# Group-normalised causal multi-head attention with residual over 32 images of 256 channels

A Trainium2 kernel in Tile, and a series of changes to it. Each change is traced through the code, then its result is given.

For each of 32 images the kernel normalises 32 channel groups, projects q, k and v on the tensor engine, and runs causal attention for 8 heads over 1024 positions, adding the input at the end. The main path is one unrolled schedule of 12 visits per image: at each step `scores` multiplies a `full` and a `half` piece of keys and queries into PSUM, the scalar engine takes `Exp`, GpSimd masks the diagonal, and `values` accumulates the products of the visit before. Work hung on a step in `at` runs between that step's `scores` and `values`, and work in `after` runs behind them. Tile orders the engines, while `bank_free` orders the four `half` products, which share the two PSUM banks of `short`. The exponentials are taken without a maximum, so `check_sums` records whether every row sum lies in range, and `shifted` recomputes everything if one does not.

## The reference

~~~python
import numpy as np
import jax
import jax.numpy as jnp
def _softmax(x, axis=-1):
    return jax.nn.softmax(x, axis=axis)
def _gelu(x):
    return jax.nn.gelu(x, approximate=True)
def _silu(x):
    return jax.nn.silu(x)
def _sigmoid(x):
    return jax.nn.sigmoid(x)
def _layernorm(x, axis=-1, eps=1e-5):
    m = jnp.mean(x, axis=axis, keepdims=True)
    v = jnp.var(x, axis=axis, keepdims=True)
    return (x - m) / jnp.sqrt(v + eps)
def _scatter_add(tgt, idx, src, axis=0):
    return tgt.at[idx].add(src)
def _segment_sum(src, seg, n):
    return jax.ops.segment_sum(src, seg, n)
kernel_name = 'mk_conv_preact_d1_conv_nchw256_8b64b0'
def setup_inputs(seed: int = 0):
    np.random.seed(seed)
    _w = jnp.asarray
    def _rec_inputs():
        import jax
        import jax.numpy as jnp
        _gk = jax.random.key(seed)
        x = 7.22e-05 + 1 * jax.random.normal(jax.random.fold_in(_gk, 1), (32, 256, 32, 32), jnp.float32)
        return x
    x = _rec_inputs()
    def _L0_conv_setup():
        import jax, jax.numpy as jnp
        import numpy as np
        N_HEADS = 8
        EMBED_C = 256
        OUT_C = 256
        MASK_CENTER = True
        def _to_multihead(t):
            B, C, S = t.shape
            return jnp.transpose(t.reshape(B, N_HEADS, C // N_HEADS, S), (0, 1, 3, 2))
        key = jax.random.key(seed)
        ks = jax.random.split(key, 5)
        B, C, H, W = (32, 256, 32, 32)
        x = jax.random.normal(ks[0], (B, C, H, W), dtype=jnp.float32)
        s = 1.0 / np.sqrt(C)
        q_w = jax.random.normal(ks[1], (EMBED_C, C), dtype=jnp.float32) * s
        q_b = jax.random.normal(ks[2], (EMBED_C,), dtype=jnp.float32) * s
        kv_w = jax.random.normal(ks[3], (EMBED_C + OUT_C, C), dtype=jnp.float32) * s
        kv_b = jax.random.normal(ks[4], (EMBED_C + OUT_C,), dtype=jnp.float32) * s
        return {'x': x, 'q_w': q_w, 'q_b': q_b, 'kv_w': kv_w, 'kv_b': kv_b}
    _L0_conv_all = _L0_conv_setup()
    _L0_conv_in = {k: v for k, v in _L0_conv_all.items() if k in ('q_w', 'q_b', 'kv_w', 'kv_b', )}
    del _L0_conv_all
    return {
        "x": x,
        "L0_conv_q_w": _L0_conv_in["q_w"],
        "L0_conv_q_b": _L0_conv_in["q_b"],
        "L0_conv_kv_w": _L0_conv_in["kv_w"],
        "L0_conv_kv_b": _L0_conv_in["kv_b"],
    }
def reference(x, L0_conv_q_w, L0_conv_q_b, L0_conv_kv_w, L0_conv_kv_b):
    import jax
    import jax.numpy as jnp
    def _L0_conv_ref(x, q_w, q_b, kv_w, kv_b):
        import jax, jax.numpy as jnp
        import numpy as np
        N_HEADS = 8
        EMBED_C = 256
        OUT_C = 256
        MASK_CENTER = True
        def _to_multihead(t):
            B, C, S = t.shape
            return jnp.transpose(t.reshape(B, N_HEADS, C // N_HEADS, S), (0, 1, 3, 2))
        B, C, H, W = x.shape
        S = H * W
        xf = x.reshape(B, C, S)
        q = jnp.einsum('oc,bcs->bos', q_w, xf) + q_b[None, :, None]
        kv = jnp.einsum('oc,bcs->bos', kv_w, xf) + kv_b[None, :, None]
        k, v = (kv[:, :EMBED_C], kv[:, EMBED_C:])
        q = _to_multihead(q)
        k = _to_multihead(k)
        v = _to_multihead(v)
        dk = k.shape[-1]
        mask = jnp.tril(jnp.ones((S, S), dtype=x.dtype), -int(MASK_CENTER))
        scores = jnp.einsum('bhqd,bhkd->bhqk', q, k) / jnp.sqrt(jnp.asarray(dk, x.dtype))
        scores = jnp.where(mask == 0, jnp.asarray(-10000.0, x.dtype), scores)
        attn = jax.nn.softmax(scores, axis=-1)
        attn = jnp.where(mask == 0, jnp.asarray(0.0, x.dtype), attn)
        out = jnp.einsum('bhqk,bhkd->bhqd', attn, v)
        out = jnp.transpose(out, (0, 1, 3, 2)).reshape(B, OUT_C, H, W)
        return out
    def _gn(v, G=32, eps=1e-5):
        B_, C_, H_, W_ = v.shape
        g = v.reshape(B_, G, C_ // G, H_, W_)
        m = jnp.mean(g, axis=(2, 3, 4), keepdims=True)
        s = jnp.var(g, axis=(2, 3, 4), keepdims=True)
        return ((g - m) / jnp.sqrt(s + eps)).reshape(v.shape)
    def _ln_c(v, eps=1e-6):
        m = jnp.mean(v, axis=1, keepdims=True)
        s = jnp.var(v, axis=1, keepdims=True)
        return (v - m) / jnp.sqrt(s + eps)
    def _ln_t(v, eps=1e-5):
        m = jnp.mean(v, axis=-1, keepdims=True)
        s = jnp.var(v, axis=-1, keepdims=True)
        return (v - m) / jnp.sqrt(s + eps)
    def _to_tokens(v):
        B_, C_, H_, W_ = v.shape
        return v.reshape(B_, C_, H_ * W_).transpose(0, 2, 1)
    def _from_tokens(t, like):
        B_, C_, H_, W_ = like.shape
        return t.transpose(0, 2, 1).reshape(B_, C_, H_, W_)
    x = x + _L0_conv_ref(_gn(x), L0_conv_q_w, L0_conv_q_b, L0_conv_kv_w, L0_conv_kv_b)
    return x
~~~

## The kernel

This version passes the check below.

~~~python
import math
from contextlib import ExitStack
import concourse.bass as bass
import concourse.tile as tile
from concourse import mybir
from concourse.masks import make_identity
from concourse._compat import with_exitstack
F32 = mybir.dt.float32
I32 = mybir.dt.int32
AF = mybir.ActivationFunctionType
ALU = mybir.AluOpType
AX = mybir.AxisListType
ENG = mybir.EngineType
PSUM = bass.MemoryType.PSUM
P = 128
HD = 32
CPG = 8
HALF = 512
MASKED = -10000.0
LOWEST = -1.0e30
SUM_MIN = 1.0e-20
SUM_MAX = 1.0e20
HALFBANK = HALF // 2
ROW = 64
@with_exitstack
def tile_norm_attention_residual(
    ctx: ExitStack,
    tc: tile.TileContext,
    x: bass.AP,
    q_w: bass.AP,
    q_b: bass.AP,
    kv_w: bass.AP,
    kv_b: bass.AP,
    out: bass.AP,
):
    nc = tc.nc
    B, C, H, W = x.shape
    S = H * W
    NG = C // P
    NB = S // P
    NH = S // HALF
    BPH = HALF // P
    SCALE = 1.0 / math.sqrt(HD)
    const = ctx.enter_context(tc.tile_pool(name="const", bufs=1))
    x_in = x.rearrange("b (g p) h w -> b p g (h w)", p=P)
    x_out = out.rearrange("b (g p) h w -> b p g (h w)", p=P)
    ident = const.tile([P, P], F32, name="ident")
    make_identity(nc, ident)
    ones = const.tile([P, 1], F32, name="ones")
    nc.gpsimd.memset(ones, 1.0)
    power = const.tile([P, NG], F32, name="power")
    nc.gpsimd.memset(power, -0.5)
    pick = const.tile([P, HD], F32, name="pick")
    nc.gpsimd.memset(pick, 1.0)
    avg = const.tile([P, P // CPG, CPG], F32, name="avg")
    nc.gpsimd.memset(avg, 1.0 / CPG)
    nc.gpsimd.affine_select(
        out=avg, in_=avg, pattern=[[-CPG, P // CPG], [0, CPG]],
        compare_op=ALU.is_ge, fill=0.0, base=0, channel_multiplier=1,
    )
    nc.gpsimd.affine_select(
        out=avg, in_=avg, pattern=[[CPG, P // CPG], [0, CPG]],
        compare_op=ALU.is_ge, fill=0.0, base=CPG - 1, channel_multiplier=-1,
    )
    avg = avg.rearrange("p a b -> p (a b)")
    in_range = const.tile([P, ROW], F32, name="in_range")
    nc.gpsimd.memset(in_range, 1.0)
    eps = const.tile([P, 1], F32, name="eps")
    nc.gpsimd.memset(eps, 1e-5)
    wT = const.tile([P, NG, 3 * C], F32, name="wT")
    qk_bias = const.tile([P, 2, NG], F32, name="qk_bias")
    v_bias_col = const.tile([P, NG], F32, name="v_bias_col")
    v_bias = const.tile([P, C], F32, name="v_bias")
    def load_weights():
        with tc.tile_pool(name="wload", bufs=3) as wload, tc.tile_pool(name="ps_w", bufs=2, space=PSUM) as ps_w:
            wns = [wload.tile([P, NG, C], F32, tag="wn", name=f"wn_{n}") for n in range(3)]
            for wn, w in zip(wns, (q_w, kv_w[0:C], kv_w[C : 2 * C])):
                nc.scalar.dma_start(out=wn, in_=w.rearrange("(o p) c -> p o c", p=P))
            nc.scalar.dma_start(out=qk_bias[:, 0, :], in_=q_b.rearrange("(g p) -> p g", p=P))
            nc.scalar.dma_start(out=qk_bias[:, 1, :], in_=kv_b[0:C].rearrange("(g p) -> p g", p=P))
            nc.scalar.dma_start(out=v_bias_col, in_=kv_b[C : 2 * C].rearrange("(g p) -> p g", p=P))
            nc.scalar.dma_start(out=v_bias, in_=kv_b[C : 2 * C].rearrange("(o c) -> o c", o=1).broadcast_to([P, C]))
            nc.gpsimd.tensor_scalar_mul(qk_bias[:, 0, :], qk_bias[:, 0, :], SCALE)
            for n, wn in enumerate(wns):
                for cc in range(NG):
                    pt = ps_w.tile([P, C], F32, tag="pt", name=f"wt_{n}_{cc}")
                    for o in range(NG):
                        nc.tensor.transpose(pt[:, o * P : (o + 1) * P], wn[:, o, cc * P : (cc + 1) * P], ident)
                    nc.scalar.copy(wT[:, cc, n * C : (n + 1) * C], pt)
    def unshifted():
        live = {}
        bank_free = tc.alloc_semaphore("bank_free")
        xpool = tc.alloc_tile_pool(name="xpool", bufs=4)
        def load(b):
            live["x", b] = xpool.tile([P, NG, S], F32, tag="x", name=f"x_{b}")
            for g in range(NG):
                nc.sync.dma_start(out=live["x", b][:, g, :], in_=x_in[b, :, g, :])
        for b in range(min(2, B)):
            load(b)
        load_weights()
        work = tc.alloc_tile_pool(name="work", bufs=2)
        qkpool = tc.alloc_tile_pool(name="qkpool", bufs=3)
        epool = tc.alloc_tile_pool(name="epool", bufs=3)
        small = tc.alloc_tile_pool(name="small", bufs=2)
        dram = tc.alloc_tile_pool(name="dram", bufs=2, space=bass.MemoryType.DRAM)
        ps_s = tc.alloc_tile_pool(name="ps_s", bufs=3, space=PSUM)
        ps_o = tc.alloc_tile_pool(name="ps_o", bufs=1, space=PSUM)
        ps_m = tc.alloc_tile_pool(name="ps_m", bufs=1, space=PSUM)
        pools = [xpool, work, qkpool, epool, small, dram, ps_s, ps_o, ps_m]
        def misc(name):
            return ps_m.tile([P, HALF], F32, tag="misc", name=name)
        def product(out, lhsT, rhs, start=True, stop=True):
            for c in range(P // HD):
                part = slice(HD * c, HD * (c + 1))
                nc.tensor.matmul(
                    out[part], lhsT=lhsT[:, part], rhs=rhs, start=start, stop=stop, skip_group_check=True
                )
        def norm_channels(b, g):
            if g == 0:
                live["mv", b] = small.tile([P, NG, 2], F32, tag="mv", name=f"mv_{b}")
            st = small.tile([P, NH, 6], F32, tag="st", name=f"st_{b}_{g}")
            for c in range(NH):
                nc.vector.bn_stats(st[:, c, :], live["x", b][:, g, c * HALF : (c + 1) * HALF])
            nc.vector.bn_aggr(live["mv", b][:, g, :], st)
        def norm_mean(b):
            mv = live["mv", b]
            pm = misc(f"pm_{b}")
            product(pm[:, :NG], avg, mv[:, :, 0])
            mean = small.tile([P, NG], F32, tag="mean", name=f"mean_{b}")
            nc.scalar.copy(mean, pm[:, :NG])
            live["mean", b] = mean
        def norm_deviation(b):
            mv, mean = live["mv", b], live["mean", b]
            dev = small.tile([P, NG], F32, tag="dev", name=f"dev_{b}")
            nc.vector.tensor_sub(dev, mv[:, :, 0], mean)
            nc.vector.tensor_mul(dev, dev, dev)
            nc.vector.tensor_add(dev, dev, mv[:, :, 1])
            live["dev", b] = dev
        def norm_variance(b):
            pv = misc(f"pv_{b}")
            product(pv[:, :NG], avg, live.pop(("dev", b)))
            rstd = small.tile([P, NG], F32, tag="rstd", name=f"rstd_{b}")
            nc.scalar.activation(rstd, pv[:, :NG], AF.Identity, bias=eps)
            live["rstd", b] = rstd
        def norm_rstd(b):
            nc.gpsimd.tensor_tensor(live["rstd", b], live["rstd", b], power, ALU.pow)
        def norm_apply(b, cols):
            if cols.start == 0:
                live["xn", b] = work.tile([P, NG, S], F32, tag="xn", name=f"xn_{b}")
            mean, rstd = live["mean", b], live["rstd", b]
            for g in range(NG):
                nc.vector.tensor_scalar(
                    live["xn", b][:, g, cols], live["x", b][:, g, cols],
                    mean[:, g : g + 1], rstd[:, g : g + 1], ALU.subtract, ALU.mult,
                )
        def project_qk(b, g, n, hf):
            key = ("qk"[n], b, g)
            if hf == 0:
                live[key] = qkpool.tile([P, S], F32, tag="qk"[n], name=f"{'qk'[n]}_{b}_{g}")
            cols = slice(hf * HALF, (hf + 1) * HALF)
            pp = misc(f"pp_{b}_{g}_{n}_{hf}")
            for cc in range(NG):
                product(
                    pp, wT[:, cc, n * C + g * P : n * C + (g + 1) * P], live["xn", b][:, cc, cols],
                    start=cc == 0, stop=cc == NG - 1,
                )
            nc.scalar.activation(
                live[key][:, cols], pp, AF.Identity, bias=qk_bias[:, n, g : g + 1], scale=(SCALE, 1.0)[n],
            )
        def project_v(b, n):
            if n == 0:
                live["v", b] = work.tile([P, NB, C], F32, tag="v", name=f"v_{b}")
            pp = misc(f"ppv_{b}_{n}").rearrange("p (s c) -> p s c", c=C)
            for s in range(2):
                for cc in range(NG):
                    product(
                        pp[:, s, :], live["xn", b][:, cc, (2 * n + s) * P : (2 * n + s + 1) * P],
                        wT[:, cc, 2 * C : 3 * C], start=cc == 0, stop=cc == NG - 1,
                    )
            nc.scalar.copy(live["v", b][:, 2 * n : 2 * n + 2, :], pp)
        def projections(b):
            qk = [[lambda g=g, hf=hf, n=n: project_qk(b, g, n, hf) for n in range(2)] for g in range(NG) for hf in range(NH)]
            v = [lambda n=n: project_v(b, n) for n in range(NB // 2)]
            return qk[0] + v[:1] + qk[1] + v[1:3] + qk[2] + v[3:] + qk[3]
        def piece(g, hf, k, part=None):
            d = k - hf * BPH
            if d == 1:
                blocks = [(k, slice(P, HALF), slice(P, HALF)), (k + 2, slice(0, P), slice(3 * P, HALF))]
            elif d == 2:
                blocks = [(k, slice(0, HALFBANK), slice(HALFBANK, HALF))]
            elif part is not None:
                blocks = [(k, slice(0, HALFBANK), slice(part * HALFBANK, (part + 1) * HALFBANK))]
            else:
                blocks = [(k, slice(0, HALF), slice(0, HALF))]
            return g, hf, k, part, tuple(blocks)
        def scores_of(pc, pair, j, name):
            b, (g, hf, k, part, blocks) = pc
            rows = slice(HD * j, HD * (j + 1))
            for kb, cols, of in blocks:
                ins = nc.tensor.matmul(
                    pair[:, cols], lhsT=live["k", b, g][rows, kb * P : (kb + 1) * P],
                    rhs=live["q", b, g][rows, hf * HALF + of.start : hf * HALF + of.stop],
                    start=True, stop=True, skip_group_check=True,
                )
            return ins
        def mask(pc, e):
            g, hf, k, part, blocks = pc
            if k < hf * BPH:
                return
            n = len(blocks)
            diagonal = e[:, :, : n * P].rearrange("p j (n q) -> p j n q", q=P)
            nc.gpsimd.affine_select(
                out=diagonal, in_=diagonal, pattern=[[0, 4], [0, n], [1, P]],
                compare_op=ALU.is_gt, fill=0.0, base=0, channel_multiplier=-1,
            )
            if k == 0:
                nc.gpsimd.memset(e[0:1, :, 0:1], 1.0)
        def scores(b, full, half):
            tag = "e0" if full[2] == 0 else "e"
            name = f"{b}_{full[0]}_{full[1]}_{full[2]}"
            e = epool.tile([P, 4, HALF], F32, tag=tag, name=f"{tag}_{name}")
            eh = epool.tile([P, 4, HALFBANK], F32, tag="eh", bufs=4, name=f"eh_{name}")
            pairs = [ps_s.tile([P, 2, HALF], F32, tag="sT", name=f"sT_{name}_{a}") for a in range(3)]
            short = pairs[2].rearrange("p bank (n q) -> p bank n q", n=2)
            first = [scores_of((b, half), short[:, j % 2, 1, :], j, name) for j in (2, 3)]
            for j in range(4):
                scores_of((b, full), pairs[j // 2][:, j % 2, :], j, name)
            for ins in first:
                ins.then_inc(bank_free, 1)
                tc.no_tile_sem_insts.add(ins.ins.name)
            live["free"] = live.get("free", 0) + len(first)
            wait = nc.tensor.wait_ge(bank_free, live["free"])
            for ins in first:
                tc.declare_no_dep(wait.ins, ins.ins, reason="the semaphore orders them")
            for j in range(2):
                lo = scores_of((b, half), short[:, j, 0, :], j, name)
                for ins in first:
                    tc.declare_no_dep(lo.ins, ins.ins, reason="the semaphore orders them")
            for a in range(2):
                nc.scalar.activation(e[:, 2 * a : 2 * a + 2, :], pairs[a], AF.Exp)
            exp = nc.scalar.activation(eh.rearrange("p (n bank) q -> p bank n q", n=2), short, AF.Exp)
            for ins in first:
                tc.add_to_no_dep_group(f"first_{name}", ins.ins)
                tc.add_to_no_dep_group("first", ins.ins)
            tc.declare_no_dep(exp.ins, group=f"first_{name}", reason="through the last two products")
            tc.declare_fence(exp.ins, group=f"first_{name}")
            mask(full, e)
            mask(half, eh)
            live["e", b, full], live["e", b, half] = e, eh
        def values(b, pc):
            g, hf, k, part, blocks = pc
            first, last = k == 0, k == hf * BPH + (1 if hf == 0 else 2)
            e = live.pop(("e", b, pc))
            if first:
                live["acc"] = ps_o.tile([P, HALF], F32, tag="acc", name=f"acc_{b}_{g}_{hf}")
                live["sum", b, g, hf] = e
            acc, total = live["acc"], live["sum", b, g, hf]
            for kb, cols, of in blocks:
                for j in range(4):
                    h = 4 * g + j
                    nc.tensor.matmul(
                        acc[HD * j : HD * (j + 1), of], lhsT=live["v", b][:, kb, h * HD : (h + 1) * HD],
                        rhs=e[:, j, cols], start=first, stop=last, skip_group_check=True,
                    )
                if not first:
                    nc.vector.tensor_add(total[:, :, of], total[:, :, of], e[:, :, cols])
            if last:
                if (g, hf) == (0, 0):
                    live["num", b] = work.tile([P, NG, S], F32, tag="num", name=f"num_{b}")
                nc.scalar.copy(live["num", b][:, g, hf * HALF : (hf + 1) * HALF], acc)
        def sums(b, g, hf):
            n = NH * g + hf
            total = live.pop(("sum", b, g, hf))
            pd = misc(f"pd_{b}_{n}")
            for j in range(4):
                nc.tensor.matmul(
                    pd[HD * j : HD * (j + 1), :], lhsT=pick, rhs=total[:, j, :],
                    start=True, stop=True, skip_group_check=True,
                )
            den = small.tile([P, HALF], F32, tag="den", name=f"den_{b}_{n}")
            nc.scalar.copy(den, pd)
            live["pd", b] = pd
            if n == 0:
                live["sums", b] = dram.tile([4, 4, HALF], F32, tag="sums", name=f"sums_{b}")
            nc.sync.dma_start(out=live["sums", b][n], in_=den[::HD, :])
        def spread_rows(t):
            return t.rearrange("n j (r c) -> (n j r) c", c=ROW)
        def gather(b, ns):
            if ns.start == 0:
                live["rows", b] = small.tile([P, ROW], F32, tag="rows", name=f"rows_{b}")
            part = slice(ns.start * HD, ns.stop * HD)
            nc.sync.dma_start(out=live["rows", b][part], in_=spread_rows(live["sums", b])[part])
        def check_sums(b, ns):
            part = slice(ns.start * HD, ns.stop * HD)
            rows, ok = live["rows", b][part], in_range[part]
            nc.vector.scalar_tensor_tensor(ok, rows, SUM_MIN, ok, ALU.is_ge, ALU.mult)
            nc.vector.scalar_tensor_tensor(ok, rows, SUM_MAX, ok, ALU.is_le, ALU.mult)
        def invert(b, ns):
            part = slice(ns.start * HD, ns.stop * HD)
            inv = small.tile([P, ROW], F32, tag="inv", name=f"inv_{b}")
            nc.vector.reciprocal(inv[part], live["rows", b][part])
            live["inv", b] = dram.tile([4, 4, HALF], F32, tag="inv", name=f"inverses_{b}")
            nc.sync.dma_start(out=spread_rows(live["inv", b])[part], in_=inv[part])
            live["rb", b] = work.tile([P, NG, S], F32, tag="rb", name=f"rb_{b}")
            for n in ns:
                g, hf = divmod(n, NH)
                nc.sync.dma_start(
                    out=live["rb", b][:, g, hf * HALF : (hf + 1) * HALF],
                    in_=live["inv", b][n].unsqueeze(1).broadcast_to([4, HD, HALF]),
                )
        def finish(b, n, within=slice(0, HALF)):
            g, hf = divmod(n, NH)
            cols = slice(hf * HALF + within.start, hf * HALF + within.stop)
            num, rb, xt = live["num", b], live["rb", b], live["x", b]
            nc.vector.tensor_mul(rb[:, g, cols], num[:, g, cols], rb[:, g, cols])
            nc.vector.scalar_tensor_tensor(
                rb[:, g, cols], rb[:, g, cols], v_bias_col[:, g : g + 1], xt[:, g, cols], ALU.add, ALU.add
            )
            if cols.start == 0:
                nc.vector.tensor_copy(rb[:, g, 0:1], xt[:, g, 0:1])
            nc.sync.dma_start(out=x_out[b, :, g, cols], in_=rb[:, g, cols])
        def finish_last(b):
            g, hf = NG - 1, NH - 1
            for c in range(2):
                within = slice(c * HALF // 2, (c + 1) * HALF // 2)
                nc.vector.reciprocal(
                    live["rb", b][:, g, hf * HALF + within.start : hf * HALF + within.stop], live["pd", b][:, within]
                )
                finish(b, 3, within)
        visits, products = [], []
        for g in range(NG):
            f = [[piece(g, 0, k) for k in range(3)], [piece(g, 1, k) for k in range(7)]]
            h = {(k, n): piece(g, 1, k, n) for k in (1, 2) for n in range(2)}
            visits += [
                (f[0][0], f[0][2]), (f[0][1], h[1, 0]), (f[1][0], h[1, 1]),
                (f[1][3], h[2, 0]), (f[1][4], h[2, 1]), (f[1][5], f[1][6]),
            ]
            products += [
                (f[0][0], f[0][2]), (f[0][1],), (f[1][0], h[1, 0], h[1, 1]),
                (f[1][3], h[2, 0]), (f[1][4], h[2, 1]), (f[1][5], f[1][6]),
            ]
        N = len(visits)
        at, after = {}, {}
        def when(i, f, where=at):
            where.setdefault(i, []).append(f)
        def prepare(b, whens):
            both = [slice(hf * HALF, (hf + 1) * HALF) for hf in range(NH)]
            for n, f in zip(whens, (
                lambda: norm_channels(b, 0), lambda: norm_channels(b, 1), lambda: norm_mean(b),
                lambda: norm_deviation(b), lambda: norm_variance(b), lambda: norm_rstd(b),
                lambda: norm_apply(b, both[0]), lambda: norm_apply(b, both[1]),
            )):
                if n is None:
                    f()
                else:
                    when(n, f, after)
        PROJECT = (-4, -3, -2, -1, 0, 1, 2, 3, 4, 5, 6, 7)
        PREPARE = (-22, -21, -20, -19, -18, -16, -11, -11)
        SUMS = (3, 7, 9, 13)
        FINISH = (N + 7, N + 7, N + 8, N + 9)
        every = range(4)
        with tc.manual_schedule(engines={ENG.PE, ENG.Activation, ENG.DVE, ENG.Pool}):
            prepare(0, [None] * 8)
            units = projections(0)
            for n, f in zip((None, None, 0, 0, 0, 1) + PROJECT[6:], units[:2] + units[4:5] + units[2:4] + units[5:]):
                if n is None:
                    f()
                else:
                    when(n, f)
            if B > 1:
                prepare(1, (None, None, 0, 1, 2, 3, 3, 3))
            for b in range(B):
                first, last = b * N, b == B - 1
                if b >= 1:
                    for n, f in zip(PROJECT, projections(b)):
                        when(first + n, f)
                if b >= 2:
                    when(max(first - 2 * N - 1, 0), lambda b=b: load(b))
                    prepare(b, [first + n for n in PREPARE])
                for n in every:
                    v = first + (N if last and n == 3 else SUMS[n])
                    when(v, lambda b=b, n=n: sums(b, *divmod(n, NH)), after)
                if not last:
                    when(first + N + 2, lambda b=b: gather(b, every))
                    when(first + N + 4, lambda b=b: check_sums(b, every))
                    when(first + N + 4, lambda b=b: invert(b, every))
                    for n in every:
                        when(first + FINISH[n], lambda b=b, n=n: finish(b, n), after)
                else:
                    when(first + N - 2, lambda b=b: gather(b, every[:3]))
                    when(first + N - 1, lambda b=b: check_sums(b, every[:3]))
                    when(first + N - 1, lambda b=b: invert(b, every[:3]))
                    for n in every[:3]:
                        when(first + N, lambda b=b, n=n: finish(b, n), after)
                    when(first + N, lambda b=b: gather(b, every[3:]), after)
                    when(first + N, lambda b=b: finish_last(b), after)
                    when(first + N, lambda b=b: check_sums(b, every[3:]), after)
            for i in range(B * N + 1):
                if i < B * N:
                    scores(i // N, *visits[i % N])
                for f in at.pop(i, ()):
                    f()
                if i:
                    for pc in products[(i - 1) % N]:
                        values((i - 1) // N, pc)
                for f in after.pop(i, ()):
                    f()
            assert not at and not after
            worst = const.tile([P, 1], F32, name="worst")
            nc.vector.tensor_reduce(worst, in_range, AX.X, ALU.min)
            pc = misc("pc")
            nc.tensor.matmul(pc[0:1, 0:1], lhsT=worst, rhs=ones, start=True, stop=True)
            outside = const.tile([1, 1], I32, name="outside")
            nc.vector.tensor_scalar(outside, pc[0:1, 0:1], -1.0, float(P), ALU.mult, ALU.add)
        for p in reversed(pools):
            p.release()
        for ins in nc.cur_bb.bb.instructions:
            if "TilePoolBoundary op=release" in ins.concise():
                tc.declare_no_dep(ins, group="first", reason="exponentials behind them are waited for")
        return outside
    def shifted():
        with ExitStack() as inner:
            pool = inner.enter_context(tc.tile_pool(name="g_pool", bufs=1))
            rows = inner.enter_context(tc.tile_pool(name="g_rows", bufs=2))
            ps_a = inner.enter_context(tc.tile_pool(name="g_ps_a", bufs=2, space=PSUM))
            ps_b = inner.enter_context(tc.tile_pool(name="g_ps_b", bufs=2, space=PSUM))
            ps_c = inner.enter_context(tc.tile_pool(name="g_ps_c", bufs=2, space=PSUM))
            masked_bias = pool.tile([P, 1], F32, name="masked_bias")
            nc.gpsimd.memset(masked_bias, MASKED)
            hidden_i = pool.tile([P, NB], I32, name="hidden_i")
            nc.gpsimd.iota(hidden_i, pattern=[[-P, NB]], base=S, channel_multiplier=-1)
            hidden = pool.tile([P, NB], F32, name="hidden")
            nc.vector.tensor_copy(hidden, hidden_i)
            mask = pool.tile([P, P], F32, name="mask")
            nc.gpsimd.memset(mask, 0.0)
            nc.gpsimd.affine_select(
                out=mask, in_=mask, pattern=[[-1, P]],
                compare_op=ALU.is_gt, fill=LOWEST, base=0, channel_multiplier=1,
            )
            with tc.For_i(0, B, 1) as b:
                xt = pool.tile([P, NG, S], F32, name="g_x")
                nc.sync.dma_start(out=xt, in_=x_in[bass.ds(b, 1)].rearrange("o p g s -> p (o g) s"))
                mv = rows.tile([P, NG, 2], F32, name="g_mv")
                for g in range(NG):
                    st = rows.tile([P, NH, 6], F32, name="g_st")
                    for c in range(NH):
                        nc.vector.bn_stats(st[:, c, :], xt[:, g, c * HALF : (c + 1) * HALF])
                    nc.vector.bn_aggr(mv[:, g, :], st)
                pm = ps_c.tile([P, HALF], F32, tag="c", name="g_pm")
                nc.tensor.matmul(pm[:, :NG], lhsT=avg, rhs=mv[:, :, 0], start=True, stop=True)
                mean = rows.tile([P, NG], F32, name="g_mean")
                nc.vector.tensor_copy(mean, pm[:, :NG])
                dev = rows.tile([P, NG], F32, name="g_dev")
                nc.vector.tensor_sub(dev, mv[:, :, 0], mean)
                nc.vector.tensor_mul(dev, dev, dev)
                nc.vector.tensor_add(dev, dev, mv[:, :, 1])
                pv = ps_c.tile([P, HALF], F32, tag="c", name="g_pv")
                nc.tensor.matmul(pv[:, :NG], lhsT=avg, rhs=dev, start=True, stop=True)
                rstd = rows.tile([P, NG], F32, name="g_rstd")
                nc.vector.tensor_scalar_add(rstd, pv[:, :NG], 1e-5)
                nc.gpsimd.tensor_tensor(rstd, rstd, power, ALU.pow)
                xn = pool.tile([P, NG, S], F32, name="g_xn")
                for g in range(NG):
                    nc.vector.tensor_scalar(
                        xn[:, g, :], xt[:, g, :], mean[:, g : g + 1], rstd[:, g : g + 1], ALU.subtract, ALU.mult
                    )
                v = pool.tile([P, NB, C], F32, name="g_v")
                for k in range(NB):
                    pp = ps_c.tile([P, HALF], F32, tag="c", name="g_ppv")
                    for cc in range(NG):
                        nc.tensor.matmul(
                            pp[:, :C], lhsT=xn[:, cc, k * P : (k + 1) * P], rhs=wT[:, cc, 2 * C : 3 * C],
                            start=cc == 0, stop=cc == NG - 1,
                        )
                    nc.vector.tensor_add(v[:, k, :], pp[:, :C], v_bias)
                y = pool.tile([P, NG, S], F32, name="g_y")
                for g in range(NG):
                    qk = []
                    for n in range(2):
                        t = pool.tile([P, S], F32, name=f"g_{'qk'[n]}")
                        for hf in range(NH):
                            pp = ps_c.tile([P, HALF], F32, tag="c", name="g_pp")
                            for cc in range(NG):
                                nc.tensor.matmul(
                                    pp, lhsT=wT[:, cc, n * C + g * P : n * C + (g + 1) * P],
                                    rhs=xn[:, cc, hf * HALF : (hf + 1) * HALF], start=cc == 0, stop=cc == NG - 1,
                                )
                            nc.scalar.activation(
                                t[:, hf * HALF : (hf + 1) * HALF], pp, AF.Identity,
                                bias=qk_bias[:, n, g : g + 1], scale=(SCALE, 1.0)[n],
                            )
                        qk.append(t)
                    q, kk = qk
                    for i in range(NB):
                        n_k = (i + 1) * P
                        acc = ps_c.tile([P, HALF], F32, tag="c", name="g_acc")
                        for j in range(4):
                            part = slice(HD * j, HD * (j + 1))
                            h = 4 * g + j
                            sc = ps_a.tile([P, S], F32, tag="sc", name="g_sc")
                            for k0 in range(0, n_k, HALF):
                                k1 = min(k0 + HALF, n_k)
                                nc.tensor.matmul(
                                    sc[:, k0:k1], lhsT=q[part, i * P : (i + 1) * P], rhs=kk[part, k0:k1],
                                    start=True, stop=True,
                                )
                            diagonal = sc[:, i * P : n_k]
                            nc.vector.tensor_add(diagonal, diagonal, mask)
                            shift = rows.tile([P, 1], F32, name="g_shift")
                            nc.vector.tensor_reduce(shift, sc[:, :n_k], AX.X, ALU.max)
                            nc.vector.tensor_scalar(shift, shift, -1.0, -MASKED, ALU.mult, ALU.min)
                            rest = rows.tile([P, 1], F32, name="g_rest")
                            nc.scalar.activation(rest, shift, AF.Exp, bias=masked_bias)
                            nc.vector.tensor_mul(rest, rest, hidden[:, i : i + 1])
                            e = rows.tile([P, S], F32, name="g_e")
                            total = rows.tile([P, 1], F32, name="g_total")
                            nc.scalar.activation(e[:, :n_k], sc[:, :n_k], AF.Exp, bias=shift, accum_out=total)
                            nc.vector.tensor_add(total, total, rest)
                            nc.vector.reciprocal(total, total)
                            nc.vector.tensor_scalar(e[:, :n_k], e[:, :n_k], total, None, ALU.mult)
                            eT = rows.tile([P, NB, P], F32, name="g_eT")
                            for k in range(i + 1):
                                pt = ps_b.tile([P, P], F32, tag="pt", name="g_pt")
                                nc.tensor.transpose(pt, e[:, k * P : (k + 1) * P], ident)
                                nc.vector.tensor_copy(eT[:, k, :], pt)
                            for k in range(i + 1):
                                nc.tensor.matmul(
                                    acc[part, :P], lhsT=v[:, k, h * HD : (h + 1) * HD], rhs=eT[:, k, :],
                                    start=k == 0, stop=k == i, skip_group_check=True,
                                )
                        cols = slice(i * P, n_k)
                        nc.vector.tensor_add(y[:, g, cols], xt[:, g, cols], acc[:, :P])
                nc.sync.dma_start(out=x_out[bass.ds(b, 1)].rearrange("o p g s -> p (o g) s"), in_=y)
    outside = unshifted()
    again = nc.values_load(outside[0:1, 0:1], min_val=0, max_val=P)
    with tc.If(again > 0):
        shifted()
_INS = ["x", "L0_conv_q_w", "L0_conv_q_b", "L0_conv_kv_w", "L0_conv_kv_b"]
def kernel(**inputs):
    import numpy as _np
    import concourse.bacc as _bacc
    import concourse.tile as _tile
    from concourse import mybir as _mybir
    from concourse.bass_utils import run_bass_kernel_spmd as _run
    nc = _bacc.Bacc("TRN2", target_bir_lowering=False, num_devices=1)
    arrays, args = {}, []
    for name in _INS:
        a = _np.ascontiguousarray(inputs[name])
        arrays[f"in_{name}_dram"] = a
        args.append(nc.dram_tensor(f"in_{name}_dram", a.shape, _mybir.dt.from_np(a.dtype), kind="ExternalInput").ap())
    shape = inputs["x"].shape
    args.append(nc.dram_tensor("out_0_dram", shape, _mybir.dt.float32, kind="ExternalOutput").ap())
    with _tile.TileContext(nc) as tc:
        tile_norm_attention_residual(tc, *args)
    r = _run(nc, [arrays], core_ids=[0])
    return r.results[0]["out_0_dram"]
~~~

## The check

Each version is built for the chip and then run in the instruction-level simulator with its race detector on. The run must end, and the outputs must be finite and agree with the reference within bounds. A version can fail by a data race (a PSUM bank conflict among them), a semaphore race, a deadlock, NaN or inf, wrong values, a read of memory that it has not written, or a refusal by the build. The simulator fills memory that was never written with NaN and refuses most reads of bytes that still belong to an earlier tile. Tile gives a tile its slot at its first write; tiles of one tag take their slots in the order in which the code first writes them, while other ready work may be reordered; a deadlock over slots is found when the kernel is built.

## Change 1, to the kernel above

~~~diff
--- before.py
+++ after.py
@@ -227,7 +227,6 @@
                 scores_of((b, full), pairs[j // 2][:, j % 2, :], j, name)
             for ins in first:
                 ins.then_inc(bank_free, 1)
-                tc.no_tile_sem_insts.add(ins.ins.name)
             live["free"] = live.get("free", 0) + len(first)
             wait = nc.tensor.wait_ge(bank_free, live["free"])
             for ins in first:
~~~

The change drops the line that adds each matmul in `first` to `tc.no_tile_sem_insts`, leaving its `bank_free` increment and the declared exemptions in place. Two things are to be checked: whether each matmul in `first` can carry a Tile completion increment beside its `bank_free` increment, and whether the `Exp` over `short` is still ordered behind both `first` products through the last two products.

`first` holds two matmuls, the products of heads 2 and 3 into `short`. `ins.then_inc(bank_free, 1)` puts one semaphore update on each. A matmul here has room for a single update, and each matmul in `first`, once outside `no_tile_sem_insts`, is ordered by an update of Tile's own. The dropped line made the only entries in that set. The declared exemptions strike dependencies between pairs of instructions; they do not take a matmul out of Tile's count. When the context closes and the updates are assigned, the first such matmul is head 2's product of visit 0, and `bank_free` already holds its one place.

`live["free"]` rises by 2 per call, matching two increments. `nc.tensor.wait_ge(bank_free, live["free"])` stands in front of the products of heads 0 and 1, so these start only after both `first` products have completed. The `Exp` over `short` reads what they write and waits for them, so that order stands. The build still ends at head 2's product, which is asked to carry two updates.

Verdict: the build refuses it.

Result: the version was refused by the build.

~~~text
AssertionError: I-227: the kernel's semaphore updates (bank_free) are all that bass accepts on this instruction, which leaves Tile no room for the update it orders the instruction by. Put the kernel's then_inc on a later instruction.
  line 552, in kernel: with _tile.TileContext(nc) as tc:
~~~

## Change 2, to the kernel above

~~~diff
--- before.py
+++ after.py
@@ -89,7 +89,6 @@
                     nc.scalar.copy(wT[:, cc, n * C : (n + 1) * C], pt)
     def unshifted():
         live = {}
-        bank_free = tc.alloc_semaphore("bank_free")
         xpool = tc.alloc_tile_pool(name="xpool", bufs=4)
         def load(b):
             live["x", b] = xpool.tile([P, NG, S], F32, tag="x", name=f"x_{b}")
@@ -99,8 +98,8 @@
             load(b)
         load_weights()
         work = tc.alloc_tile_pool(name="work", bufs=2)
-        qkpool = tc.alloc_tile_pool(name="qkpool", bufs=3)
-        epool = tc.alloc_tile_pool(name="epool", bufs=3)
+        qkpool = tc.alloc_tile_pool(name="qkpool", bufs=4)
+        epool = tc.alloc_tile_pool(name="epool", bufs=4)
         small = tc.alloc_tile_pool(name="small", bufs=2)
         dram = tc.alloc_tile_pool(name="dram", bufs=2, space=bass.MemoryType.DRAM)
         ps_s = tc.alloc_tile_pool(name="ps_s", bufs=3, space=PSUM)
@@ -222,28 +221,15 @@
             eh = epool.tile([P, 4, HALFBANK], F32, tag="eh", bufs=4, name=f"eh_{name}")
             pairs = [ps_s.tile([P, 2, HALF], F32, tag="sT", name=f"sT_{name}_{a}") for a in range(3)]
             short = pairs[2].rearrange("p bank (n q) -> p bank n q", n=2)
-            first = [scores_of((b, half), short[:, j % 2, 1, :], j, name) for j in (2, 3)]
+            for j in (2, 3):
+                scores_of((b, half), short[:, j % 2, 1, :], j, name)
             for j in range(4):
                 scores_of((b, full), pairs[j // 2][:, j % 2, :], j, name)
-            for ins in first:
-                ins.then_inc(bank_free, 1)
-                tc.no_tile_sem_insts.add(ins.ins.name)
-            live["free"] = live.get("free", 0) + len(first)
-            wait = nc.tensor.wait_ge(bank_free, live["free"])
-            for ins in first:
-                tc.declare_no_dep(wait.ins, ins.ins, reason="the semaphore orders them")
             for j in range(2):
-                lo = scores_of((b, half), short[:, j, 0, :], j, name)
-                for ins in first:
-                    tc.declare_no_dep(lo.ins, ins.ins, reason="the semaphore orders them")
+                scores_of((b, half), short[:, j, 0, :], j, name)
             for a in range(2):
                 nc.scalar.activation(e[:, 2 * a : 2 * a + 2, :], pairs[a], AF.Exp)
-            exp = nc.scalar.activation(eh.rearrange("p (n bank) q -> p bank n q", n=2), short, AF.Exp)
-            for ins in first:
-                tc.add_to_no_dep_group(f"first_{name}", ins.ins)
-                tc.add_to_no_dep_group("first", ins.ins)
-            tc.declare_no_dep(exp.ins, group=f"first_{name}", reason="through the last two products")
-            tc.declare_fence(exp.ins, group=f"first_{name}")
+            nc.scalar.activation(eh.rearrange("p (n bank) q -> p bank n q", n=2), short, AF.Exp)
             mask(full, e)
             mask(half, eh)
             live["e", b, full], live["e", b, half] = e, eh
@@ -414,9 +400,6 @@
             nc.vector.tensor_scalar(outside, pc[0:1, 0:1], -1.0, float(P), ALU.mult, ALU.add)
         for p in reversed(pools):
             p.release()
-        for ins in nc.cur_bb.bb.instructions:
-            if "TilePoolBoundary op=release" in ins.concise():
-                tc.declare_no_dep(ins, group="first", reason="exponentials behind them are waited for")
         return outside
     def shifted():
         with ExitStack() as inner:
~~~

The change removes `bank_free` and every dependency exemption around it, leaving the order of the `short` products to Tile, and raises `qkpool` and `epool` to four buffers. Two things are to be checked: whether all pools live together fit in a partition's usable SBUF, and whether the `short` products of heads 0 and 1 are kept behind those of heads 2 and 3 in the shared PSUM banks.

When `epool` is placed, `const`, `xpool`, `work` and `qkpool` are live. `const` holds `wT` at 6 KiB per partition, `v_bias` at 1 KiB, and `ident` and `avg` at 0.5 KiB each: 8 KiB before its small tiles. `xpool` has 4 slots of 8 KiB, 32 KiB. `work` has four tags of 8 KiB in 2 slots, 64 KiB. `qkpool` now has two tags of 4 KiB in 4 slots, 32 KiB. That is 136 KiB.

The Trainium skill's page "SBUF — State Buffer" gives about 208 KiB usable per partition, so less than 72 KiB remains. `epool` asks for `e0` and `e` at 8 KiB in 4 slots each, 64 KiB, and `eh` at 4 KiB in its own 4 slots, 16 KiB: 80 KiB. It does not fit.

The products of heads 2 and 0 also share bank 0 of `short` from different row tiles, as heads 3 and 1 share bank 1, and no semaphore wait separates them any more. That second fault shows only when instructions run; the pool fails earlier, while the kernel is built.

Verdict: the build refuses it.

Result: the version was refused by the build.

~~~text
ValueError: Not enough space for pool "epool" with 80 kb per partition, max_allocated=0 in MemoryType.SB. There was 71.25 kb per partition left
  Pool allocated at kernel.py:102
  line 537, in kernel: tile_norm_attention_residual(tc, *args)
~~~

## Change 3, to the kernel above

~~~diff
--- before.py
+++ after.py
@@ -361,8 +361,7 @@
         every = range(4)
         with tc.manual_schedule(engines={ENG.PE, ENG.Activation, ENG.DVE, ENG.Pool}):
             prepare(0, [None] * 8)
-            units = projections(0)
-            for n, f in zip((None, None, 0, 0, 0, 1) + PROJECT[6:], units[:2] + units[4:5] + units[2:4] + units[5:]):
+            for n, f in zip((None, None, 0, 0, 1, 1) + PROJECT[6:], projections(0)):
                 if n is None:
                     f()
                 else:
~~~

The change issues the first batch's projection units in the plain order of `projections(0)`, which moves the second half of `k` for group 0 from step 0 to step 1. Two things are to be checked: whether every `scores` call comes after the `project_qk` calls that write the `q` and `k` columns it reads, and whether every `values` call comes after the `project_v` that writes its `v` blocks.

Each step runs `scores`, then `at`, then `values` for the visit before. `q` and `k` of group 0, first half, are issued ahead of the loop. `zip` now puts `v` unit 0 and second-half `q` at step 0, second-half `k` and `v` unit 1 at step 1, and the rest at steps 2 to 7 as `PROJECT[6:]` gives. Visit 0 reads first-half columns only. Visit 1 is the first to read second-half `q`, through `h[1, 0]`; step 0 wrote it. Visits 1 to 3 use key blocks 0 to 3, so second-half `k` is first read at visit 4, behind step 1. Group 1 gets `q` and `k` at steps 3 and 4 for visit 6, second-half `q` at 6 for visit 7, second-half `k` at 7 for visit 10.

`project_v(b, n)` writes blocks 2n and 2n+1. `values` at step 1 reads blocks 0 and 2, from units issued at step 0 and in `at` of step 1. Block 4 is read at step 5 and written at step 2; blocks 5 to 7 are read at step 6, with unit 3 written at step 5. Every write is issued before its reader.

Verdict: it passes the check.

Result: the version passed the check.

## Change 4, to the kernel above

~~~diff
--- before.py
+++ after.py
@@ -227,21 +227,15 @@
                 scores_of((b, full), pairs[j // 2][:, j % 2, :], j, name)
             for ins in first:
                 ins.then_inc(bank_free, 1)
-                tc.no_tile_sem_insts.add(ins.ins.name)
             live["free"] = live.get("free", 0) + len(first)
-            wait = nc.tensor.wait_ge(bank_free, live["free"])
-            for ins in first:
-                tc.declare_no_dep(wait.ins, ins.ins, reason="the semaphore orders them")
+            nc.tensor.wait_ge(bank_free, live["free"])
             for j in range(2):
-                lo = scores_of((b, half), short[:, j, 0, :], j, name)
-                for ins in first:
-                    tc.declare_no_dep(lo.ins, ins.ins, reason="the semaphore orders them")
+                scores_of((b, half), short[:, j, 0, :], j, name)
             for a in range(2):
                 nc.scalar.activation(e[:, 2 * a : 2 * a + 2, :], pairs[a], AF.Exp)
             exp = nc.scalar.activation(eh.rearrange("p (n bank) q -> p bank n q", n=2), short, AF.Exp)
             for ins in first:
                 tc.add_to_no_dep_group(f"first_{name}", ins.ins)
-                tc.add_to_no_dep_group("first", ins.ins)
             tc.declare_no_dep(exp.ins, group=f"first_{name}", reason="through the last two products")
             tc.declare_fence(exp.ins, group=f"first_{name}")
             mask(full, e)
~~~

The change removes the `no_tile_sem_insts` entries, the exemptions on the wait and the last two products, and the additions to group `first`, keeping `bank_free` and the release loop. Two things are to be checked: whether each `first` matmul can carry a Tile increment beside its `bank_free` increment, and whether the release loop's `declare_no_dep` on group `first` is valid with no member added.

Each matmul in `first` gets its own `ins.then_inc(bank_free, 1)`. A matmul here has room for one semaphore update. `tc.no_tile_sem_insts.add(ins.ins.name)` was the line that told Tile to leave these matmuls without an update of its own, and no other line fills that set. With it gone the two products are ordinary instructions to Tile, which orders each by an update on it. The removed exemptions leave the wait and the products of heads 0 and 1 as further dependents of `first`. Head 2's product in visit 0 is the first one reached when the context closes, and its only place is taken by `bank_free`.

In the release loop, `tc.declare_no_dep(ins, group="first", ...)` names a group that no line joins now. An empty group yields no pair to exempt, so the call strikes nothing and is harmless in itself. The releases keep their dependencies on the `first` products. The build stops at the matmul that would have to carry `bank_free` and Tile's update together.

Verdict: the build refuses it.

Result: the version was refused by the build.

~~~text
AssertionError: I-227: the kernel's semaphore updates (bank_free) are all that bass accepts on this instruction, which leaves Tile no room for the update it orders the instruction by. Put the kernel's then_inc on a later instruction.
  line 547, in kernel: with _tile.TileContext(nc) as tc:
~~~

## Change 5, to the kernel above

~~~diff
--- before.py
+++ after.py
@@ -89,7 +89,6 @@
                     nc.scalar.copy(wT[:, cc, n * C : (n + 1) * C], pt)
     def unshifted():
         live = {}
-        bank_free = tc.alloc_semaphore("bank_free")
         xpool = tc.alloc_tile_pool(name="xpool", bufs=4)
         def load(b):
             live["x", b] = xpool.tile([P, NG, S], F32, tag="x", name=f"x_{b}")
@@ -222,28 +221,15 @@
             eh = epool.tile([P, 4, HALFBANK], F32, tag="eh", bufs=4, name=f"eh_{name}")
             pairs = [ps_s.tile([P, 2, HALF], F32, tag="sT", name=f"sT_{name}_{a}") for a in range(3)]
             short = pairs[2].rearrange("p bank (n q) -> p bank n q", n=2)
-            first = [scores_of((b, half), short[:, j % 2, 1, :], j, name) for j in (2, 3)]
+            for j in (2, 3):
+                scores_of((b, half), short[:, j % 2, 1, :], j, name)
             for j in range(4):
                 scores_of((b, full), pairs[j // 2][:, j % 2, :], j, name)
-            for ins in first:
-                ins.then_inc(bank_free, 1)
-                tc.no_tile_sem_insts.add(ins.ins.name)
-            live["free"] = live.get("free", 0) + len(first)
-            wait = nc.tensor.wait_ge(bank_free, live["free"])
-            for ins in first:
-                tc.declare_no_dep(wait.ins, ins.ins, reason="the semaphore orders them")
             for j in range(2):
-                lo = scores_of((b, half), short[:, j, 0, :], j, name)
-                for ins in first:
-                    tc.declare_no_dep(lo.ins, ins.ins, reason="the semaphore orders them")
+                scores_of((b, half), short[:, j, 0, :], j, name)
             for a in range(2):
                 nc.scalar.activation(e[:, 2 * a : 2 * a + 2, :], pairs[a], AF.Exp)
-            exp = nc.scalar.activation(eh.rearrange("p (n bank) q -> p bank n q", n=2), short, AF.Exp)
-            for ins in first:
-                tc.add_to_no_dep_group(f"first_{name}", ins.ins)
-                tc.add_to_no_dep_group("first", ins.ins)
-            tc.declare_no_dep(exp.ins, group=f"first_{name}", reason="through the last two products")
-            tc.declare_fence(exp.ins, group=f"first_{name}")
+            nc.scalar.activation(eh.rearrange("p (n bank) q -> p bank n q", n=2), short, AF.Exp)
             mask(full, e)
             mask(half, eh)
             live["e", b, full], live["e", b, half] = e, eh
~~~

The change removes `bank_free` and the exemptions inside `scores`, leaving the `short` products to Tile, while the loop over pool releases still names group `first`. Two things are to be checked: whether `declare_no_dep` with `group="first"` is valid when nothing joins that group, and whether the `short` products of heads 0 and 1 are kept behind those of heads 2 and 3 in the shared PSUM banks.

The loop over releases calls `tc.declare_no_dep(ins, group="first", ...)`, and no line adds a member to `first` now. With no member there is no pair to exempt. The `short` products carry Tile's ordinary updates, so the releases can be ordered behind them; this place is sound.

In visit 0, `short` is `pairs[2]` over two banks. Head 2's product writes `short[:, 0, 1, :]`, columns 256 to 511 of bank 0, with operands on partitions 64 to 95. Head 3 and four `full` products follow, and then head 0's product writes `short[:, 0, 0, :]`, columns 0 to 255 of the same bank, with operands on partitions 0 to 31. Both cover all 128 output partitions. They are different row tiles, which the array runs concurrently. The Trainium skill's page "PSUM — Partial Sum Buffer" says row tiles must not write one bank and quadrant together, and that software must synchronise them.

With `wait_ge` gone, only their order on one queue remains, and Tile adds no wait between them. No wait or drain orders head 0's product behind head 2's: a bank conflict, and at 256 columns an error on the chip if the two writes overlap.

Verdict: it fails with a data race.

Result: the version failed with a data race.

~~~text
PsumBankConflict: PSUM bank conflict (core 0): PE WRITE(sT_0_0_0_0_2_226) and the earlier PE WRITE(sT_0_0_0_0_2_226) both use PSUM bank 0, partitions 0-31, and nothing orders them: the earlier instruction is PE instruction #37 and engine PE is only synchronized with PE instructions through #36. PSUM collision: two Tensor Engine matmuls from different row tiles (stationary operands at SBUF partitions 64 and 0, tiling mode 32x128) write the same PSUM bank quadrant (partitions 0-127 and 0-127) without ordering. The PE array runs different row tiles of one tiling mode concurrently; on trn2 this is NRT error 1004 (PSUM_COLLISION) at 4 or more fp32 columns per matmul and silently wrong sums at 1-2 columns. Order the two with a semaphore wait, or put them on different banks. (neuron-cc's scheduler fences such pairs, in a pass concourse does not run; Tile serializes the accesses to each PSUM bank.)
[cut]
~~~

## Change 6, to the kernel above

~~~diff
--- before.py
+++ after.py
@@ -227,15 +227,10 @@
                 scores_of((b, full), pairs[j // 2][:, j % 2, :], j, name)
             for ins in first:
                 ins.then_inc(bank_free, 1)
-                tc.no_tile_sem_insts.add(ins.ins.name)
             live["free"] = live.get("free", 0) + len(first)
-            wait = nc.tensor.wait_ge(bank_free, live["free"])
-            for ins in first:
-                tc.declare_no_dep(wait.ins, ins.ins, reason="the semaphore orders them")
+            nc.tensor.wait_ge(bank_free, live["free"])
             for j in range(2):
-                lo = scores_of((b, half), short[:, j, 0, :], j, name)
-                for ins in first:
-                    tc.declare_no_dep(lo.ins, ins.ins, reason="the semaphore orders them")
+                scores_of((b, half), short[:, j, 0, :], j, name)
             for a in range(2):
                 nc.scalar.activation(e[:, 2 * a : 2 * a + 2, :], pairs[a], AF.Exp)
             exp = nc.scalar.activation(eh.rearrange("p (n bank) q -> p bank n q", n=2), short, AF.Exp)
@@ -414,9 +409,6 @@
             nc.vector.tensor_scalar(outside, pc[0:1, 0:1], -1.0, float(P), ALU.mult, ALU.add)
         for p in reversed(pools):
             p.release()
-        for ins in nc.cur_bb.bb.instructions:
-            if "TilePoolBoundary op=release" in ins.concise():
-                tc.declare_no_dep(ins, group="first", reason="exponentials behind them are waited for")
         return outside
     def shifted():
         with ExitStack() as inner:
~~~

The change keeps `bank_free` but removes the `no_tile_sem_insts` entries, the exemptions on the wait and the last two products, and the loop exempting pool releases from group `first`. Two things are to be checked: whether each `first` matmul can carry a Tile increment beside its `bank_free` increment, and whether the pool releases can wait on the `first` products that the fenced `Exp` is exempt from.

`ins.then_inc(bank_free, 1)` still gives each of the two matmuls in `first` one semaphore update, and a matmul here has room for one. The set `no_tile_sem_insts` now stays empty, because the only line that filled it is gone. Tile therefore orders both products by updates of its own. The wait and the products of heads 0 and 1 have lost their exemptions too, so they count as dependents again. Updates are assigned when the context closes, and the first matmul that already carries the kernel's update is head 2's product of visit 0. It has no place for Tile's.

The loop that exempted the releases from group `first` is gone, so the `add_to_no_dep_group("first", ...)` calls fill a group that no declaration uses. Any release that depends on the `first` products keeps that dependency. The one semaphore these raise is `bank_free`, and the only wait on it is the tensor engine's `wait_ge`. Ordering a release by such a product needs Tile's update on it, which leads back to the occupied place. The kernel is not built.

Verdict: the build refuses it.

Result: the version was refused by the build.

~~~text
AssertionError: I-227: the kernel's semaphore updates (bank_free) are all that bass accepts on this instruction, which leaves Tile no room for the update it orders the instruction by. Put the kernel's then_inc on a later instruction.
  line 545, in kernel: with _tile.TileContext(nc) as tc:
~~~
